# A change to a kernel

A Trainium2 kernel in Tile. Each change is traced through the code before it is run; then its result is given, and at the end why.

## The inputs

From the reference program:

~~~python
kernel_name = 'mk_conv_preact_d4_conv_nchw128_4a3cc7'
~~~

The reference program's inputs, by name, type and shape:

~~~text
x: float32 [8, 128, 64, 64]
L0_conv_conv_w: float32 [64, 64, 3, 3]
L0_conv_conv_b: float32 [64]
L0_conv_expand_w: float32 [64, 128]
L0_conv_concat_w: float32 [128, 64]
L0_conv_concat_b: float32 [64]
L0_conv_ln_g: float32 [64]
L0_conv_ln_b: float32 [64]
L0_conv_in_w: float32 [64, 256]
L0_conv_in_b: float32 [256]
L0_conv_conv1d_w: float32 [3, 128]
L0_conv_conv1d_b: float32 [128]
L0_conv_xproj_w: float32 [128, 36]
L0_conv_dt_w: float32 [4, 128]
L0_conv_dt_b: float32 [128]
L0_conv_A_log: float32 [128, 16]
L0_conv_D_ssm: float32 [128]
L0_conv_out_w: float32 [128, 64]
L0_conv_out_b: float32 [64]
L1_conv_w_down: float32 [128, 128, 9]
L1_conv_w_up: float32 [128, 128, 9]
L1_conv_w_right: float32 [128, 128, 9]
L1_conv_w_left: float32 [128, 128, 9]
L2_conv_w1: float32 [128, 128, 5, 1]
L2_conv_w3: float32 [128, 1, 3, 1]
L2_conv_w4: float32 [128, 3, 1, 8]
L3_conv_offset_w: float32 [27, 128, 3, 3]
L3_conv_offset_b: float32 [27]
L3_conv_dcn_w: float32 [128, 128, 3, 3]
L3_conv_dcn_b: float32 [128]
L3_conv_gamma: float32 [128]
L3_conv_beta: float32 [128]
~~~

## The kernel

This version passes the check below. Parts that the changes do not touch are left out, as marked.

~~~python
from contextlib import ExitStack
import numpy as np
import concourse.bass as bass
import concourse.tile as tile
from concourse import mybir
from concourse._compat import with_exitstack
from concourse.masks import make_identity
F32 = mybir.dt.float32
I32 = mybir.dt.int32
AF = mybir.ActivationFunctionType
ALU = mybir.AluOpType
PSUM = bass.MemoryType.PSUM
DRAM = bass.MemoryType.DRAM
P = 128
B, C, H, W = 8, 128, 64, 64
HW = H * W
NB2 = B // 2
GC, D, DI, N, R, KC = 64, 64, 128, 16, 4, 3
T = 512
TR = T // W
NCH = HW // T
KK = 9
SIDE = H + 3
SX = W + 4
NT = HW // P
@with_exitstack
def conv_preact_kernel(ctx: ExitStack, tc: tile.TileContext, a: dict, out: bass.AP):
# ... lines 28 to 30 left out
    const = ctx.enter_context(tc.tile_pool(name="const", bufs=1))
    dram = ctx.enter_context(tc.tile_pool(name="dram", bufs=1, space=DRAM))
    ident = const.tile([P, P], F32, name="ident")
    make_identity(nc, ident)
    gmat = const.tile([P, P], F32, name="gmat")
    nc.gpsimd.memset(gmat, 0.25)
    gview = gmat.rearrange("p (g q) -> p g q", q=4)
    nc.gpsimd.affine_select(
        out=gview, in_=gview, pattern=[[-4, 32], [0, 4]], compare_op=ALU.is_ge,
        fill=0.0, base=0, channel_multiplier=1,
    )
    nc.gpsimd.affine_select(
        out=gview, in_=gview, pattern=[[4, 32], [0, 4]], compare_op=ALU.is_ge,
        fill=0.0, base=3, channel_multiplier=-1,
    )
    eps = const.tile([P, 1], F32, name="eps")
    nc.gpsimd.memset(eps, 1e-5)
    x1d = [dram.tile([C, HW], F32, name=f"x1d{b}") for b in range(B)]
    x2d = [dram.tile([C, HW], F32, name=f"x2d{b}") for b in range(B)]
    od = [dram.tile([C, HW], F32, name=f"od{b}") for b in range(B)]
    x3d = [dram.tile([C, HW], F32, name=f"x3d{b}") for b in range(B)]
# ... lines 52 to 90 stand in the diff
def layer0(tc, a, ident, gmat, x_in, x1d, norm1):
    nc = tc.nc
    CH = 2 * T
    CR = CH // W
    NCK = HW // CH
    with ExitStack() as ctx:
        wp = ctx.enter_context(tc.tile_pool(name="l0w", bufs=1))
        w2 = ctx.enter_context(tc.tile_pool(name="l0", bufs=2))
        pu = ctx.enter_context(tc.tile_pool(name="l0u", bufs=2, space=PSUM))
        pdt = ctx.enter_context(tc.tile_pool(name="l0dt", bufs=1, space=PSUM))
        py = ctx.enter_context(tc.tile_pool(name="l0y", bufs=1, space=PSUM))
        pg = ctx.enter_context(tc.tile_pool(name="l0g", bufs=1, space=PSUM))
        def load(name, shape, *parts):
            t = wp.tile(shape, F32, name=name)
# ... lines 105 to 112 left out
        xproj_w = load("xproj_w", [DI, R + 2 * N], (ALL, a["xproj_w"]))
# ... lines 114 to 124 left out
        a_neg = load("a_neg", [DI, N], (ALL, a["A_log"]))
# ... lines 126 to 129 left out
        with tc.manual_schedule():
            nc.scalar.preload_act_table_set("exp_and_others")
            nc.vector.tensor_add(out_b, out_b, concat_b)
            eps = wp.tile([P, 1], F32, name="eps0")
            nc.gpsimd.memset(eps, 1e-5)
            def ps_g(name):
                return pg.tile([P, T], F32, tag="g", name=name)
            avg = wp.tile([P, P], F32, name="avg")
# ... lines 138 to 142 left out
            ec = wp.tile([D, D], F32, name="ec")
            nc.vector.tensor_copy(ec, ps[LO, 0:D])
            row = wp.tile([D, 1], F32, name="row")
            nc.vector.reduce_sum(row, ec, axis=mybir.AxisListType.X)
            nc.vector.tensor_scalar_mul(row, row, -1.0 / D)
            ecc = wp.tile([D, D], F32, name="ecc")
# ... lines 149 to 151 left out
            cbc = wp.tile([P, 1], F32, name="cbc")
# ... lines 153 to 160 left out
            w_k = wp.tile([P, KC, DI], F32, name="w_k")
# ... lines 162 to 164 left out
            b_xc = wp.tile([DI, KC], F32, name="b_xc")
# ... lines 166 to 168 left out
            nc.vector.tensor_scalar(b_xc, b_xc, in_b[:, 0:1], c1_b, ALU.mult, ALU.add)
            ps = ps_g("ps_dt")
            nc.tensor.matmul(ps[:, 0:DI], lhsT=xdt_t, rhs=dt_w, start=True, stop=True)
            w_dt = wp.tile([DI, DI], F32, name="w_dt")
            nc.vector.tensor_copy(w_dt, ps[:, 0:DI])
            w_bc = wp.tile([DI, 2, 8, N], F32, name="w_bc")
            for i in range(2):
                nc.vector.tensor_copy(
                    w_bc[:, i], xproj_w[:, R + i * N : R + (i + 1) * N].unsqueeze(1).to_broadcast([DI, 8, N])
# ... lines 178 to 180 left out
            quad = wp.tile([P, 32], F32, name="quad")
            nc.vector.tensor_copy(quad, ident[:, 0:32])
            for j in range(1, 4):
                nc.vector.tensor_add(quad, quad, ident[:, 32 * j : 32 * j + 32])
            m_u = wp.tile([P, 4, 8, N], F32, name="m_u")
            nc.vector.tensor_copy(
                m_u, quad.rearrange("p (r d) -> p r d", d=8).unsqueeze(3).to_broadcast([P, 4, 8, N])
            )
            m_dt = wp.tile([P, 4, 8, N], F32, name="m_dt")
            nc.vector.tensor_mul(
                m_dt, m_u, a_neg.unsqueeze(1).unsqueeze(1).to_broadcast([P, 4, 8, N])
            )
            m_y = wp.tile([P, 4, 32], F32, name="m_y")
# ... lines 194 to 202 left out
            def norm_product(mv, gm, name):
                ps = ps_g("ps_gn")
                nc.tensor.matmul(ps[:, 0:1], lhsT=gmat, rhs=mv[:, 0:1], start=True, stop=True)
# ... lines 206 to 208 left out
                nc.vector.scalar_tensor_tensor(
                    dm[:, 1:2], dm[:, 0:1], dm[:, 0:1], mv[:, 1:2], ALU.mult, ALU.add
                )
                ps = ps_g("ps_gv")
                nc.tensor.matmul(ps[:, 0:1], lhsT=gmat, rhs=dm[:, 1:2], start=True, stop=True)
                nc.vector.tensor_copy(dm[:, 2:3], ps[:, 0:1])
                return dm[:, 2:3]
            total = B * NCK
# ... lines 217 to 220 left out
            def logs(halves):
                for e, ln in halves:
                    nc.scalar.activation(ln, e, AF.Ln, bias=1.0)
                for v, _ in variances:
                    nc.scalar.activation(v, v, AF.Ln, bias=eps)
                nc.scalar.preload_act_table_set("exp_and_others")
                for v, rs in variances:
                    nc.scalar.activation(rs, v, AF.Exp, scale=-0.5)
                variances.clear()
            def at(when, what):
                events.setdefault(when, []).append(what)
            def plan_stats(b, t0):
                st = w2.tile([P, 8, 6], F32, name="st0")
                def part(i):
                    xs = w2.tile([P, T], F32, name="x_st")
                    nc.sync.dma_start(xs, x_in[b][:, i * T : (i + 1) * T])
                    at_next = lambda: nc.vector.bn_stats(st[:, i, :], xs)
                    return at_next
                def done():
                    mv = w2.tile([P, 2], F32, name="mv0")
                    nc.vector.bn_aggr(mv, st.rearrange("p a s -> p (a s)"))
                    gm = w2.tile([P, 1], F32, name="gm0")
                    rs = w2.tile([P, 1], F32, name="rs0")
                    variances.append((norm_product(mv, gm, "n0"), rs))
                    norm0[b] = gm, rs
                for i in range(8):
                    box = {}
                    at(t0 + 2 * i, lambda i=i, box=box: box.update(f=part(i)))
                    at(t0 + 2 * i + 3, lambda box=box: box["f"]())
                at(t0 + 20, done)
            def plan_chunk(c):
                b, g = c // NCK, c % NCK
                r0 = g * CR
                t0 = 16 * c
                s = S[c] = {}
                lo, hi = max(0, r0 - 1), min(H, r0 + CR + 1)
                first = lo - (r0 - 1)
                n_rows = hi - lo
                def load_x():
                    s["xr"] = w2.tile([P, CR + 2, W], F32, name="xr", bufs=4)
                    nc.sync.dma_start(
                        s["xr"][:, first : first + n_rows, :], x_in[b].rearrange("p (r w) -> p r w", w=W)[:, lo:hi, :]
                    )
                def normalize():
                    gm, rs = norm0[b]
                    s["xn"] = w2.tile([P, CR + 2, W], F32, name="xn", bufs=4)
                    sl = slice(first, first + n_rows)
                    nc.vector.tensor_scalar(s["xn"][:, sl, :], s["xr"][:, sl, :], gm, rs, ALU.subtract, ALU.mult)
                def half_x(h, rows=LO):
                    return s["xn"][rows, 1 + 8 * h : 9 + 8 * h, :].rearrange("p r w -> p (r w)")
                def t_product():
                    ps = ps_g("ps_t")
                    for h, sl in enumerate((LO, HI)):
# ... lines 274 to 276 left out
                    nc.scalar.activation(s["sq"], ps, AF.Square, bias=cbc)
                    nc.scalar.activation(s["tc"], ps, AF.Identity, bias=cbc)
                def t_var():
                    ps = ps_g("ps_var")
                    nc.tensor.matmul(ps, lhsT=avg, rhs=s["sq"], start=True, stop=True)
                    nc.scalar.copy(s["sq"], ps)
# ... lines 283 to 325 left out
                def v_exp():
                    nc.scalar.activation(s["e"], s["e"], AF.Exp, scale=-1.0)
# ... lines 328 to 330 left out
                def v_round():
                    s["w"] = w2.tile([DI, 2, T], F32, name="w", bufs=1)
                    nc.vector.tensor_scalar(s["w"], s["e"], 1.0, 1.0, ALU.add, ALU.subtract)
# ... lines 334 to 342 left out
                def bc_product(i, h):
# ... lines 344 to 349 left out
                    nc.scalar.copy(s["bc", h][:, i], ps)
                def y_gate(h):
                    y = s["y", h] = w2.tile([DI, T], F32, name="y", bufs=3)
                    nc.vector.scalar_tensor_tensor(y, s["xc"][:, h], d_ssm, s["ps_y", h], ALU.mult, ALU.add)
# ... lines 354 to 357 left out
                def conv_taps(ks):
# ... lines 359 to 361 left out
                    for k in ks:
                        dy, dx = k // 3 - 1, k % 3 - 1
                        for h, sl in enumerate((HI, LO)):
                            q0 = r0 + 8 * h
                            o0, o1 = max(0, -(q0 + dy)), min(TR, H - q0 - dy)
                            c0, c1 = max(0, -dx), min(W, W - dx)
                            nc.tensor.matmul(
                                s["ps_c"].rearrange("p (r w) -> p r w", w=W)[sl, o0:o1, c0:c1],
                                lhsT=conv[HI, k, :],
                                rhs=s["xn"][HI, 1 + 8 * h + o0 + dy : 1 + 8 * h + o1 + dy, c0 + dx : c1 + dx],
                                start=(k == 4), stop=(k == taps[-1]),
                            )
                    if taps[-1] in ks:
                        for h, sl in enumerate((HI, LO)):
                            nc.scalar.activation(
                                s["res"][HI, h], s["ps_c"][sl], AF.Relu, bias=conv_b[sl]
                            )
                def y_product():
                    ps = ps_g("ps_o")
                    for h, sl in enumerate((LO, HI)):
                        nc.tensor.matmul(ps[sl], lhsT=ec, rhs=half_x(h), start=True, stop=False)
                    for h, sl in enumerate((LO, HI)):
                        nc.tensor.matmul(ps[sl], lhsT=out_w, rhs=s["y", h], start=False, stop=True)
                    for h, sl in enumerate((LO, HI)):
                        nc.scalar.activation(s["res"][LO, h], ps[sl], AF.Relu, bias=out_b[sl])
                def out_add():
# ... lines 388 to 391 left out
                    nc.sync.dma_start(x1d[b][:, g * CH : (g + 1) * CH], res)
                def out_stats():
                    if g == 0:
                        s["st"] = w2.tile([P, 8, 6], F32, name="st1")
                    else:
                        s["st"] = S[c - 1]["st"]
                    for h in range(2):
                        nc.vector.bn_stats(s["st"][:, 2 * g + h, :], s["res"][:, h])
                def out_norm():
                    mv = w2.tile([P, 2], F32, name="mv1")
                    nc.vector.bn_aggr(mv, s["st"].rearrange("p a s -> p (a s)"))
                    variances.append((norm_product(mv, norm1[:, b, 0:1], "n1"), norm1[:, b, 1:2]))
                def also(f, *args):
                    return lambda: f(*args)
                at(t0 - 33, load_x)
                at(t0 - 27, normalize)
                at(t0 - 25, t_product)
                at(t0 - 24, t_var)
                if c == 0:
                    at(t0 - 39, also(logs, []))
                    at(t0 - 23, also(logs, []))
                at(t0 - 21, t_norm)
                at(t0 - 19, t_edge)
                for h in range(2):
                    at(t0 - 16 + h, also(xs_product, h))
                    at(t0 - 14 + h, also(z_product, h))
                    at(t0 - 11 + h, also(v_product, h))
                    at(t0 - 6 + 2 * h, also(v_sum, h))
                    for i in range(2):
                        at(t0 - 6 + 2 * h + i, also(bc_product, i, h))
                    at(t0 + 10 + 8 * h, also(y_gate, h))
                    at(t0 + 11 + 8 * h, also(y_mul, h))
                at(t0 - 13, silu)
                at(t0 - 10, v_exp)
                at(t0 - 9, v_round)
                at(t0 - 7, v_log)
                at(t0 + 14, also(conv_taps, taps[0:5]))
                at(t0 + 15, also(conv_taps, taps[5:9]))
                at(t0 + 25, y_product)
                at(t0 + 26, out_add)
                at(t0 + 30, out_stats)
                if g == NCK - 1:
                    at(t0 + 36, out_norm)
            def where(i):
                return i // 16, i // 8 % 2, i // 2 % 4, 2 * (i % 2)
            steps = {}
            def spread(i, ps, mask, src):
                c, h, r, j0 = where(i)
                for j in (0, 1):
                    q = slice(32 * (j0 + j), 32 * (j0 + j) + 32)
                    nc.tensor.matmul(
                        ps[:, j, :],
                        lhsT=mask[q, r].rearrange("p d n -> p (d n)"),
                        rhs=S[c][src][q, h, :],
                        start=True, stop=True,
                    )
            def step_u(i):
                steps[i]["bc"] = pu.tile([P, 2, T], F32, name="u_ps")
                spread(i, steps[i]["bc"], m_u, "u")
            def step_dt(i):
                steps[i] = {"dt": pdt.tile([P, 2, T], F32, name="dt_ps")}
                spread(i, steps[i]["dt"], m_dt, "dt")
            def step_decay(i):
                da = steps[i]["da"] = w2.tile([P, 2, T], F32, name="da", bufs=3)
                nc.scalar.activation(da, steps[i]["dt"], AF.Exp)
            def step_scan(i):
                c, h, r, j0 = where(i)
                s, st = S[c], steps[i]
                if r == 0 and j0 == 0:
                    s["carry", h] = w2.tile([P, 4, 4], F32, name="carry")
                nc.vector.tensor_mul(
                    st["bc"], st["bc"], s["bc", h][:, 0].unsqueeze(1).to_broadcast([P, 2, T])
                )
                hb = st["hb"] = w2.tile([P, 2, T], F32, name="hb", bufs=5)
                for j in (0, 1):
# ... lines 467 to 472 left out
                    nc.vector.tensor_tensor_scan(
                        hb[:, j, :], st["da"][:, j, :], st["bc"][:, j, :], start, ALU.mult, ALU.add
                    )
            def step_carry(i):
                c, h, r, j0 = where(i)
                nc.scalar.copy(S[c]["carry", h][:, r, j0 : j0 + 2], steps[i]["hb"][:, :, T - 1])
            def step_weigh(i):
                c, h, r, j0 = where(i)
                hb = steps[i]["hb"]
                nc.gpsimd.tensor_mul(hb, hb, S[c]["bc", h][:, 1].unsqueeze(1).to_broadcast([P, 2, T]))
            def round_sum(i):
# ... lines 484 to 486 left out
                for j in range(4):
                    nc.tensor.matmul(
                        S[c]["ps_y", h][32 * j : 32 * j + 32, :],
                        lhsT=m_y[:, r, :],
                        rhs=steps[i + j // 2]["hb"][:, j % 2, :],
# ... lines 492 to 498 left out
            for i in range(min(events), n_steps + 60):
# ... lines 500 to 502 left out
                    step_dt(i + 2)
                if 0 <= i - 1 < n_steps:
                    step_carry(i - 1)
                if 0 <= i + 2 < n_steps:
                    step_decay(i + 2)
                if 0 <= i < n_steps:
                    step_scan(i)
                if 0 <= i - 1 < n_steps:
                    step_weigh(i - 1)
                for what in events.pop(i, ()):
                    what()
                if i % 2 and 0 <= i - 3 < n_steps:
                    round_sum(i - 3)
            logs([])
# ... lines 517 to 562 stand in the diff
    nc.vector.bn_aggr(mv, st.rearrange("p a s -> p (a s)"))
    ps = psum.tile([P, T], F32, tag=tag, name="gn_ps")
    nc.tensor.matmul(ps[:, 0:1], lhsT=gmat, rhs=mv[:, 0:1], start=True, stop=True)
    n = pool.tile([P, 4], F32, name="gn", bufs=4)
    gm, rs, shift, dm = (n[:, i : i + 1] for i in range(4))
    nc.vector.tensor_copy(gm, ps[:, 0:1])
    nc.vector.tensor_sub(dm, mv[:, 0:1], gm)
    nc.vector.scalar_tensor_tensor(rs, dm, dm, mv[:, 1:2], ALU.mult, ALU.add)
    nc.tensor.matmul(ps[:, 1:2], lhsT=gmat, rhs=rs, start=True, stop=True)
    nc.scalar.activation(rs, ps[:, 1:2], AF.Sqrt, bias=eps)
# ... lines 573 to 589 stand in the diff
        self.tc, self.ident, self.gmat, self.eps = tc, ident, gmat, eps
        self.x2d, self.x3d, self.tables, self.norm2 = x2d, x3d, tables, norm2
        self.w2, self.pp = w2, pp
        nc = self.nc = tc.nc
        self.w1 = wp.tile([P, 5, P], F32, name="w1")
        nc.sync.dma_start(self.w1, a["w1"])
        self.w3 = wp.tile([P, 3], F32, name="w3")
        nc.sync.dma_start(self.w3, a["w3"])
        w4s = wp.tile([P, 3, 8], F32, name="w4s")
        nc.sync.dma_start(w4s, a["w4"])
        self.w4 = wp.tile([P, 3, P], F32, name="w4")
        for k in range(3):
            nc.vector.tensor_copy(
                self.w4[:, k, :].rearrange("p (i g) -> p i g", g=8),
                w4s[:, k, :].unsqueeze(1).to_broadcast([P, 16, 8]),
            )
        self.offw = wp.tile([P, KK, 32], F32, name="offw")
        nc.vector.memset(self.offw, 0.0)
        nc.sync.dma_start(self.offw[:, :, 0 : 3 * KK], a["offset_w"])
        self.offb = wp.tile([P, 1], F32, name="offb")
        nc.vector.memset(self.offb, 0.0)
        for j in range(4):
            nc.sync.dma_start(self.offb[32 * j : 32 * j + 3 * KK], a["offset_b"])
        base_i = w2.tile([P, NT, 3, 3, 2], I32, tag="fi", name="base_i", bufs=1)
        for half in range(2):
            sl = slice(half * 64, half * 64 + 64)
            nc.gpsimd.iota(
                base_i[sl, :, :, :, 0], pattern=[[2, NT], [1, 3], [0, 3]],
                base=half - 1, channel_multiplier=0,
            )
            nc.gpsimd.iota(
                base_i[sl, :, :, :, 1], pattern=[[0, NT], [0, 3], [1, 3]],
                base=-1, channel_multiplier=1,
# ... lines 623 to 629 stand in the diff
            for x0 in (0, 2 + W):
                nc.sync.dma_start(
                    tab[:, x0 : x0 + 2, :], zero.rearrange("p (x c) -> p x c", x=2)
                )
            for y, c0, c1 in ((0, 0, 2 * C), (1, 0, C), (2 + H, 0, 2 * C)):
                nc.sync.dma_start(tab[y, 2 : 2 + W, c0:c1], zero[0:W, c0:c1])
        self.done = {}
    def plan(self, b):
        nc, w2, pp = self.nc, self.w2, self.pp
        events = {}
        def at(when, f, *args):
            events.setdefault(when, []).append(lambda: f(*args))
        rows = lambda ap: ap.rearrange("p (r w) -> p r w", w=W)
        x2_rows, x3_rows = rows(self.x2d[b]), rows(self.x3d[b])
# ... lines 644 to 655 stand in the diff
            nc.scalar.activation(S["xn", g][:, sl, :], S["x2", g][:, sl, :], AF.Identity, bias=shift, scale=rs)
        def t1_product(g):
            r0 = g * TR
            first, last = (r0 + 1 if g else 0), min(H, r0 + TR + 1)
            t1 = S["t1", g] = w2.tile([P, TR + 2, W], F32, name="t1")
            if g == 0:
                nc.vector.memset(t1[:, 0, :], 0.0)
            else:
                nc.scalar.copy(t1[:, 0:2, :], S["t1", g - 1][:, TR : TR + 2, :])
            if last < r0 + TR + 1:
                nc.vector.memset(t1[:, TR + 1, :], 0.0)
            for a0, a1 in ([(0, 1)] if g == 0 else []) + [(r0 + 1, last)]:
                ps = pp.tile([P, TR, W], F32, tag="l2a", name="ps_t1")
                for k in (2, 0, 1, 3, 4):
                    o0, o1 = max(a0, 2 - k), min(a1, H + 2 - k)
# ... lines 671 to 673 left out
                    nc.tensor.matmul(
                        ps[:, o0 - a0 : o1 - a0, :],
                        lhsT=self.w1[:, k, :],
# ... lines 677 to 680 left out
                nc.scalar.copy(t1[:, a0 - r0 + 1 : a1 - r0 + 1, :], ps[:, 0 : a1 - a0, :])
        def t4_product(g):
            ps = S["t4", g] = pp.tile([P, TR, W], F32, tag="l2b", name="ps_t4")
            for k in (1, 0, 2):
                dx = 2 * (k - 1)
                c0, c1 = max(0, -dx), min(W, W - dx)
                nc.tensor.matmul(
                    ps[:, :, c0:c1],
                    lhsT=self.w4[:, k, :],
                    rhs=S["xn", g][:, 1 : 1 + TR, c0 + dx : c1 + dx],
# ... lines 691 to 693 left out
        def t3_start(g):
            acc = S["acc", g] = pp.tile([P, TR, W], F32, tag="l2a", name="ps_t3")
            nc.scalar.activation(acc, S["t1", g][:, 0:TR, :], AF.Identity, scale=self.w3[:, 0:1])
        def t3_gate(g):
            acc, t1, t4 = S["acc", g], S["t1", g], S["t4", g]
            nc.vector.scalar_tensor_tensor(acc, t1[:, 1 : 1 + TR, :], self.w3[:, 1:2], acc, ALU.mult, ALU.add)
            t3 = w2.tile([P, TR, W], F32, name="t3")
            nc.vector.scalar_tensor_tensor(t3, t1[:, 2 : 2 + TR, :], self.w3[:, 2:3], acc, ALU.mult, ALU.add)
            nc.vector.tensor_mul(t4, t3, t4)
            nc.vector.tensor_add(t3, S["x2", g][:, 1 : 1 + TR, :], t4)
            S["x3", g] = t3.rearrange("p r w -> p (r w)")
            nc.sync.dma_start(self.x3d[b][:, g * T : (g + 1) * T], S["x3", g])
        def x3_stats(g):
            if g == 0:
                S["st"] = w2.tile([P, NCH, 6], F32, name="st3")
            nc.vector.bn_stats(S["st"][:, g, :], S["x3", g])
        def x3_norm_stats():
            S["n3"] = group_norm(self.tc, w2, pp, self.gmat, self.eps, S["st"], "l2a")
        HR = H // 2
        def x3_load(u):
            r0 = u * HR
            lo, hi = max(0, r0 - 1), min(H, r0 + HR + 1)
            S["x3h"] = w2.tile([P, HR + 2, W], F32, name="x3h", bufs=1)
            S["at"] = slice(lo - (r0 - 1), hi - (r0 - 1))
            if u:
                nc.vector.memset(S["x3h"][:, HR + 1, :], 0.0)
            nc.sync.dma_start(S["x3h"][:, S["at"], :], x3_rows[:, lo:hi, :])
        def x3_norm():
            rs, shift = S["n3"]
            v = S["x3h"][:, S["at"], :]
            nc.scalar.activation(v, v, AF.Identity, bias=shift, scale=rs)
        def tokens(t0):
            tab = self.tables[b].rearrange("(y x) c -> x y c", x=SX)
            tok = w2.tile([P, 4, 2, C], F32, name="tok")
            for j0 in (0, 2):
                ps = pp.tile([P, 2, 2, P], F32, tag="l2a", name="ps_tok")
                for j in range(2):
                    for dy in range(2):
                        r = 1 + 2 * ((t0 + j0 + j) % (NT // 2)) + dy
                        nc.tensor.transpose(
                            ps[:, j, dy, :], S["x3h"][:, r : r + 2, :].rearrange("p r w -> p (r w)"), self.ident
                        )
                nc.scalar.copy(tok[:, j0 : j0 + 2], ps)
            y0 = 2 * t0 + 2
            for r in range(2):
                nc.sync.dma_start(
                    tab[2 : 2 + W, y0 + r : y0 + r + 7 : 2, :],
                    tok[r * W : (r + 1) * W].rearrange("p j d c -> p j (d c)"),
                )
            if t0 == 0:
                nc.sync.dma_start(tab[2 : 2 + W, 1, C:], tok[0:W, 0, 0, :])
        def offsets(ks, u):
            if 4 in ks:
                S["off"] = pp.tile([P, TR, W], F32, tag="l2b", name="ps_off")
            for k in ks:
                dy, dx = k // 3 - 1, k % 3 - 1
                c0, c1 = max(0, -dx), min(W, W - dx)
                for j in range(4):
                    r0 = u * HR + j * TR
                    o0, o1 = max(0, -(r0 + dy)), min(TR, H - r0 - dy)
                    i0 = 1 + j * TR + dy
                    nc.tensor.matmul(
                        S["off"][32 * j : 32 * j + 32, o0:o1, c0:c1],
                        lhsT=self.offw[:, k, :],
                        rhs=S["x3h"][:, i0 + o0 : i0 + o1, c0 + dx : c1 + dx],
                        start=(k == 4),
# ... lines 760 to 766 stand in the diff
                nc.tensor.transpose(
                    ps[:, m].rearrange("p j o -> p (j o)"), omc[:, m * P : (m + 1) * P], self.ident
                )
            if u == 0:
                S["om"] = w2.tile([P, NT, 3 * KK], F32, name="om", bufs=1)
            om = S["om"][:, u * 16 : u * 16 + 16, :].rearrange("p (j m) o -> p m j o", m=4)
            for m in range(4):
                nc.scalar.copy(om[:, m], ps[:, m, :, 0 : 3 * KK])
# ... lines 775 to 782 stand in the diff
            nc.vector.tensor_scalar(pos, pos, -2.0, float(H), ALU.max, ALU.min)
            S["mask"] = w2.tile([P, NT, KK], F32, name="mask", bufs=1)
            nc.scalar.activation(S["mask"], S["om"][:, :, 2 * KK :], AF.Sigmoid)
        def floors():
            fi = w2.tile([P, NT, 2 * KK], I32, name="fi", bufs=1)
# ... lines 788 to 794 stand in the diff
            nc.vector.tensor_sub(S["pos"], S["pos"], S["fl"])
            nc.vector.tensor_scalar(S["up"], S["pos"], -1.0, 1.0, ALU.mult, ALU.add)
            S["wgt"] = w2.tile([P, NT, KK, 4], F32, name="wgt")
            S["idx"] = w2.tile([P, NT, KK], I32, name="idx")
            fy, fx = yx(S["fl"])
            lin = S["lin"] = w2.tile([P, NT, KK], F32, name="lin", bufs=1)
            nc.vector.scalar_tensor_tensor(lin, fy, float(SX), fx, ALU.mult, ALU.add)
            nc.vector.tensor_scalar_add(S["idx"], lin, float(2 * SX + 2))
        def weights(dy):
            lo, hi = S["up"], S["pos"]
            nc.vector.tensor_mul(S["lin"], S["mask"], yx((lo, hi)[dy])[0])
            for dx, w in enumerate((lo, hi)):
                nc.vector.tensor_mul(S["wgt"][:, :, :, 2 * dx + dy], S["lin"], yx(w)[1])
            if dy:
# ... lines 809 to 815 stand in the diff
            at(t + 2, t3_start, g)
            at(t + 3, t3_gate, g)
            at(t + 5, x3_stats, g)
        at(36, x3_load, 0)
        at(39, x3_norm_stats)
        for u in range(2):
            t = 44 + 16 * u
            if u:
                at(t - 1, x3_load, u)
            at(t, x3_norm)
            for i in range(4):
                at(t + 3 + 2 * i, tokens, 16 * u + 4 * i)
            for i, ks in enumerate(((4, 0, 1), (2, 3, 5), (6, 7, 8))):
                at(t + 4 + 2 * i, offsets, ks, u)
            at(t + 11, offsets_out, u)
        at(74, positions)
        at(76, floors)
        at(78, fractions)
        at(80, weights, 0)
        at(82, weights, 1)
# ... lines 836 to 861 stand in the diff
                out=got[:, k, :, :].rearrange("p q c -> p (q c)"),
                out_offset=None,
                in_=tab,
                in_offset=bass.IndirectOffsetOnAxis(ap=idx[:, t, k0 + k : k0 + k + 1], axis=0),
            )
        for k in range(G3):
            for q in (2, 3):
                nc.scalar.activation(
                    got[:, k, q, :], got[:, k, q, :], AF.Identity, scale=wgt[:, t, k0 + k, q : q + 1]
                )
        prod = self.pr_pool.tile([P, 2, T], F32, name="prod")
# ... lines 873 to 898 stand in the diff
        nc.scalar.activation(o, ps, AF.Identity, bias=self.dcn_b)
        if t0 % 4:
            self.later(2, self.store, b, t0 // 4, self.out)
# ... lines 902 to 910 stand in the diff
def finish(tc, a, eps, od, x3d, y_out, st, wp):
    nc = tc.nc
    E = 2 * T
    gamma = wp.tile([P, 1], F32, name="gamma")
    nc.sync.dma_start(gamma, a["gamma"])
    beta = wp.tile([P, 1], F32, name="beta")
    nc.sync.dma_start(beta, a["beta"])
    mv = wp.tile([P, 2], F32, name="bn_mv")
    nc.vector.bn_aggr(mv, st.rearrange("p a s -> p (a s)"))
    sc = wp.tile([P, 1], F32, name="bn_sc")
    nc.scalar.activation(sc, mv[:, 1:2], AF.Sqrt, bias=eps)
    nc.vector.reciprocal(sc, sc)
    nc.vector.tensor_mul(sc, sc, gamma)
    with tc.tile_pool(name="l3e", bufs=4) as ep:
        for b in range(B):
            for g in range(HW // E):
                s = slice(g * E, (g + 1) * E)
                x3 = ep.tile([P, E], F32, name="x3")
                nc.sync.dma_start(x3, x3d[b][:, s])
                v = ep.tile([P, E], F32, name="o_in")
                nc.sync.dma_start(v, od[b][:, s])
                nc.vector.tensor_scalar(v, v, mv[:, 0:1], sc, ALU.subtract, ALU.mult)
                nc.scalar.activation(v, v, AF.Identity, bias=beta)
# ... lines 934 to 936 left out
def layouts(i):
    col = lambda v: v.reshape(-1, 1)
    return {
        "x": i["x"],
        "conv_w": i["L0_conv_conv_w"].transpose(1, 2, 3, 0).reshape(GC, 9, GC),
        "conv_b": col(i["L0_conv_conv_b"]),
        "expand_t": i["L0_conv_expand_w"].transpose(1, 0),
        "concat_w": i["L0_conv_concat_w"],
        "concat_b": col(i["L0_conv_concat_b"]),
        "ln_g": col(i["L0_conv_ln_g"]),
        "ln_b": col(i["L0_conv_ln_b"]),
# ... lines 948 to 951 left out
        "conv1d_b": col(i["L0_conv_conv1d_b"]),
# ... lines 953 to 955 left out
        "dt_b": col(i["L0_conv_dt_b"]),
        "A_log": i["L0_conv_A_log"],
        "D_ssm": col(i["L0_conv_D_ssm"]),
        "out_w": i["L0_conv_out_w"],
        "out_b": col(i["L0_conv_out_b"]),
        "w_down": i["L1_conv_w_down"].transpose(1, 2, 0),
        "w_up": i["L1_conv_w_up"].transpose(1, 2, 0),
        "w_right": i["L1_conv_w_right"].transpose(1, 2, 0),
        "w_left": i["L1_conv_w_left"].transpose(1, 2, 0),
        "w1": i["L2_conv_w1"].reshape(C, C, 5).transpose(1, 2, 0),
        "w3": i["L2_conv_w3"].reshape(C, 3),
        "w4": i["L2_conv_w4"].reshape(C, 3, 8),
        "offset_w": i["L3_conv_offset_w"].reshape(3 * KK, C, KK).transpose(1, 2, 0),
        "offset_b": col(i["L3_conv_offset_b"]),
        "dcn_w": i["L3_conv_dcn_w"].reshape(C, C, KK).transpose(1, 2, 0),
        "dcn_b": col(i["L3_conv_dcn_b"]),
        "gamma": col(i["L3_conv_gamma"]),
        "beta": col(i["L3_conv_beta"]),
    }
def kernel(**inputs):
# ... lines 976 to 983 left out
    out = nc.dram_tensor("out", (B, C, H, W), F32, kind="ExternalOutput").ap()
# ... lines 985 to 987 left out
~~~

## The check

Each version is built for the chip and then run in the instruction-level simulator with its race detector on. The run must end, and the outputs must be finite and agree with the reference within bounds. A version can fail by a data race, a semaphore race, a deadlock, NaN or inf, wrong values, a read of memory that it has not written, or a refusal by the build. The simulator fills memory that was never written with NaN and refuses most reads of bytes that still belong to an earlier tile. Tile gives a tile its slot at its first write; tiles of one tag take their slots in the order in which the code first writes them, while other ready work may be reordered; a deadlock over slots is found when the kernel is built.

## Change 1, to the kernel above

~~~diff
--- before.py
+++ after.py
@@ -52,39 +52,60 @@
     tables = [dram.tile([SIDE * SX, 2 * C], F32, name=f"table{b}") for b in range(B)]
     norm1 = const.tile([P, B, 2], F32, name="norm1")
     layer0(tc, a, ident, gmat, x_in, x1d, norm1)
-    norm2 = {}
-    with tc.tile_pool(name="x", bufs=1) as xp, tc.tile_pool(name="l1", bufs=2) as w2, tc.tile_pool(
-        name="l1ps", bufs=4, space=PSUM
-    ) as pp, tc.manual_schedule():
-        X = [xp.tile([P, HW, NB2], F32, name=f"X{i}") for i in range(2)]
-        for i in range(2):
-            run(load_x(tc, w2, x1d, norm1, X[i], i))
-        run(propagate(tc, a, w2, pp, X))
-        for b in range(B):
-            st = w2.tile([P, NCH, 6], F32, name="st2")
-            run(residual(tc, w2, x1d, x2d, X[b // NB2], b, st))
-            norm2[b] = group_norm(tc, w2, pp, gmat, eps, st, "ps_gn")
-            keep = const.tile([P, 2], F32, name=f"norm2_{b}")
-            for i in range(2):
-                nc.vector.tensor_copy(keep[:, i : i + 1], norm2[b][i])
-            norm2[b] = keep[:, 0:1], keep[:, 1:2]
+    A, Z = range(NB2), range(NB2, B)
+    norm2 = const.tile([P, B, 2], F32, name="norm2")
     st = const.tile([P, B * NCH, 6], F32, name="bn_st")
-    with tc.tile_pool(name="l2w", bufs=1) as wp, tc.tile_pool(name="l2", bufs=2) as w2, tc.tile_pool(
-        name="l3", bufs=2) as w3, tc.tile_pool(name="l2ps", bufs=1, space=PSUM) as p2, tc.tile_pool(
-        name="l3ps", bufs=2, space=PSUM
-    ) as p3, tc.tile_pool(name="l3pr", bufs=1, space=PSUM) as pr, tc.manual_schedule():
+    with tc.tile_pool(name="x", bufs=1) as xp, tc.tile_pool(name="l1", bufs=2) as w1, tc.tile_pool(
+        name="l2w", bufs=1
+    ) as wp, tc.tile_pool(name="l2", bufs=2) as w2, tc.tile_pool(name="l3", bufs=2) as w3, tc.tile_pool(
+        name="l12ps", bufs=1, space=PSUM
+    ) as p2, tc.tile_pool(name="l3ps", bufs=2, space=PSUM) as p3, tc.tile_pool(
+        name="l3pr", bufs=1, space=PSUM
+    ) as pr, tc.manual_schedule():
+        X = xp.tile([P, HW, NB2], F32, name="X")
+        bank = p2.tile([P, T], F32, name="bank")
+        ps_l1 = bank[:, 0 : W * NB2].rearrange("p (w b) -> p w b", b=NB2)
+        ps_o = bank[:, W * NB2 :]
+        add = lambda i, b: residual(tc, w1, p2, gmat, eps, x1d, x2d, X, i, b, norm2)
+        run(load_x(tc, w1, x1d, norm1, X, A))
         two = Layer2(tc, a, ident, gmat, eps, x2d, x3d, tables, norm2, wp, w2, p2)
-        three = Layer3(tc, a, ident, tables, od, st, wp, w3, p3, pr)
+        three = Layer3(tc, a, ident, tables, od, st, wp, w3, p3, pr, ps_o)
+        run(propagate(tc, a, w1, ps_l1, X))
+        run(add(0, A[0]))
+        N = two.TICKS
         plans = {}
         for b in range(B):
             for when, what in two.plan(b).items():
-                plans.setdefault(b * two.TICKS + when, []).extend(what)
-        for n in range(min(plans), (B + 1) * two.TICKS):
-            b, i = n // two.TICKS - 1, n % two.TICKS
+                plans.setdefault(b * N + when, []).extend(what)
+        ahead = []
+        def spread(thread, steps, first, last):
+            ahead.append((thread, steps, first, last))
+        for i in (1, 2, 3):
+            spread(add(i, A[i]), NCH + 1, 12 * i - 12, 12 * i)
+        spread(load_x(tc, w1, x1d, norm1, X, Z), NB2 * NCH, 36, 52)
+        n_l1 = 4 * (H - 1)
+        L1A, L1Z = 56, NB2 * N - 28
+        spread(add(0, Z[0]), NCH + 1, L1Z, L1Z + 16)
+        for i in (1, 2, 3):
+            spread(add(i, Z[i]), NCH + 1, L1Z + 16 * i, L1Z + 16 * i + 16)
+        step = propagate(tc, a, w1, ps_l1, X)
+        taken = {}
+        for n in range(min(plans), (B + 1) * N):
+            b, i = n // N - 1, n % N
+            l1 = [(min(max(m - L1A, 0), L1Z - L1A) * n_l1) // (L1Z - L1A) for m in (n, n + 1)]
+            l1 = l1[1] - l1[0]
+            if l1:
+                next(step)
             if b >= 0:
-                three.tick(b, i, two.done[b])
+                three.tick(b, i, two.done[b], 1 if n < L1Z else 2)
+            if l1:
+                next(step)
             for f in plans.pop(n, ()):
                 f()
+            for k, (thread, steps, first, last) in enumerate(ahead):
+                while first <= n and taken.get(k, 0) < -(-steps * min(n + 1 - first, last - first) // (last - first)):
+                    taken[k] = taken.get(k, 0) + 1
+                    next(thread)
         while three.late:
             three.tick()
     finish(tc, a, eps, od, x3d, y_out, st, const)
@@ -517,46 +538,41 @@
 def run(thread):
     for _ in thread:
         pass
-def load_x(tc, pool, x1d, norm1, X, group):
+def load_x(tc, pool, x1d, norm1, X, batches):
     nc = tc.nc
-    E = 2 * T
-    for i in range(NB2):
-        b = group * NB2 + i
+    for i, b in enumerate(batches):
         gm, rs = norm1[:, b, 0:1], norm1[:, b, 1:2]
         shift = pool.tile([P, 1], F32, name="shift")
         nc.vector.scalar_tensor_tensor(shift, gm, -1.0, rs, ALU.mult, ALU.mult)
-        for s in range(0, HW, E):
-            x = pool.tile([P, E], F32, name="x1_in", bufs=4)
-            nc.sync.dma_start(x, x1d[b][:, s : s + E])
-            nc.scalar.activation(X[:, s : s + E, i], x, AF.Identity, bias=shift, scale=rs)
-        yield
-def propagate(tc, a, wp, psum, X):
+        for s in range(0, HW, T):
+            x = pool.tile([P, T], F32, name="x1", bufs=4)
+            nc.sync.dma_start(x, x1d[b][:, s : s + T])
+            nc.scalar.activation(X[:, s : s + T, i], x, AF.Identity, bias=shift, scale=rs)
+            yield
+def propagate(tc, a, wp, ps, X):
     nc = tc.nc
     K, PAD = 9, 4
     for name in ("w_down", "w_up", "w_right", "w_left"):
-        w = wp.tile([P, K, P], F32, tag="w_dir", name=name, bufs=2)
+        w = wp.tile([P, K, P], F32, tag="w_dir", name=name, bufs=1)
         nc.sync.dma_start(w, a[name])
-        if name in ("w_down", "w_up"):
-            views = [v.rearrange("p (h w) b -> p h w b", w=W) for v in X]
-        else:
-            views = [v.rearrange("p (h w) b -> p w h b", w=W) for v in X]
+        order = "p (h w) b -> p h w b" if name in ("w_down", "w_up") else "p (h w) b -> p w h b"
+        v = X.rearrange(order, w=W)
         reverse = name in ("w_up", "w_left")
         for s in range(1, H):
             cur = H - 1 - s if reverse else s
             prev = cur + 1 if reverse else cur - 1
-            for v in views:
-                ps = psum.tile([P, W, NB2], F32, name="ps_l1")
-                for k in [PAD] + [k for k in range(K) if k != PAD]:
-                    c0, c1 = max(0, PAD - k), min(W, W + PAD - k)
-                    nc.tensor.matmul(
-                        ps[:, c0:c1, :],
-                        lhsT=w[:, k, :],
-                        rhs=v[:, prev, c0 + k - PAD : c1 + k - PAD, :],
-                        start=(k == PAD),
-                        stop=(k == K - 1),
-                    )
-                nc.vector.scalar_tensor_tensor(v[:, cur], ps, 0.0, v[:, cur], ALU.max, ALU.add)
-                yield
+            for k in [PAD] + [k for k in range(K) if k != PAD]:
+                c0, c1 = max(0, PAD - k), min(W, W + PAD - k)
+                nc.tensor.matmul(
+                    ps[:, c0:c1, :],
+                    lhsT=w[:, k, :],
+                    rhs=v[:, prev, c0 + k - PAD : c1 + k - PAD, :],
+                    start=(k == PAD),
+                    stop=(k == K - 1),
+                )
+            yield
+            nc.vector.scalar_tensor_tensor(v[:, cur], ps, 0.0, v[:, cur], ALU.max, ALU.add)
+            yield
 def group_norm(tc, pool, psum, gmat, eps, st, tag):
     nc = tc.nc
     mv = pool.tile([P, 2], F32, name="gn_mv")
@@ -573,17 +589,21 @@
     nc.vector.reciprocal(rs, rs)
     nc.vector.scalar_tensor_tensor(shift, gm, -1.0, rs, ALU.mult, ALU.mult)
     return rs, shift
-def residual(tc, pool, x1d, x2d, X, b, st):
+def residual(tc, pool, psum, gmat, eps, x1d, x2d, X, i, b, norm2):
     nc = tc.nc
+    st = pool.tile([P, NCH, 6], F32, name="st2")
     for g in range(NCH):
         s = slice(g * T, (g + 1) * T)
-        x1 = pool.tile([P, T], F32, name="x1", bufs=4)
-        nc.sync.dma_start(x1, x1d[b][:, s])
-        x2 = pool.tile([P, T], F32, name="x2", bufs=4)
-        (nc.vector if g % 2 else nc.gpsimd).tensor_add(x2, x1, X[:, s, b % NB2])
-        nc.sync.dma_start(x2d[b][:, s], x2)
-        nc.vector.bn_stats(st[:, g, :], x2)
+        x = pool.tile([P, T], F32, name="x1", bufs=4)
+        nc.sync.dma_start(x, x1d[b][:, s])
+        nc.gpsimd.tensor_add(x, x, X[:, s, i])
+        nc.sync.dma_start(x2d[b][:, s], x)
+        nc.vector.bn_stats(st[:, g, :], x)
         yield
+    norm = group_norm(tc, pool, psum, gmat, eps, st, "l2a")
+    for k in range(2):
+        nc.vector.tensor_copy(norm2[:, b, k : k + 1], norm[k])
+    yield
 class Layer2:
     TICKS = 96
     def __init__(self, tc, a, ident, gmat, eps, x2d, x3d, tables, norm2, wp, w2, pp):
@@ -623,7 +643,7 @@
             )
         self.base = wp.tile([P, NT, 2 * KK], F32, name="base")
         nc.vector.tensor_copy(self.base, base_i.rearrange("p t i j c -> p t (i j c)"))
-        zero = wp.tile([SIDE, 4 * C], F32, name="zero")
+        zero = w2.tile([SIDE, 4 * C], F32, tag="x3h", name="zero", bufs=1)
         nc.vector.memset(zero, 0.0)
         for b in range(B):
             tab = tables[b].rearrange("(y x) c -> y x c", x=SX)
@@ -644,12 +664,12 @@
         S = {}
         def x2_load(g):
             lo, hi = max(0, g * TR - 1), min(H, g * TR + TR + 3)
-            S["x2", g] = w2.tile([P, TR + 4, W], F32, name="x2", bufs=3)
+            S["x2", g] = w2.tile([P, TR + 4, W], F32, name="x2")
             at_ = lo - (g * TR - 1)
             nc.sync.dma_start(S["x2", g][:, at_ : at_ + hi - lo, :], x2_rows[:, lo:hi, :])
             S["in", g] = lo, hi, at_
         def x2_norm(g):
-            rs, shift = self.norm2[b]
+            rs, shift = (self.norm2[:, b, i : i + 1] for i in range(2))
             lo, hi, at_ = S["in", g]
             S["xn", g] = w2.tile([P, TR + 4, W], F32, name="xn2")
             sl = slice(at_, at_ + hi - lo)
@@ -760,7 +780,7 @@
                         stop=(k == KK - 1),
                     )
         def offsets_out(u):
-            omc = w2.tile([P, T], F32, name="omc", bufs=1)
+            omc = w2.tile([P, T], F32, tag="t3", name="omc")
             nc.scalar.activation(omc, S["off"].rearrange("p r w -> p (r w)"), AF.Identity, bias=self.offb)
             ps = pp.tile([P, 4, 4, 32], F32, tag="l2a", name="ps_om")
             for m in range(4):
@@ -775,8 +795,8 @@
         def yx(ap):
             v = ap.rearrange("p t (k c) -> p t k c", c=2)
             return v[:, :, :, 0], v[:, :, :, 1]
-        def tile18(name):
-            return w2.tile([P, NT, 2 * KK], F32, name=name, bufs=1)
+        def tile18(name, tag=None):
+            return w2.tile([P, NT, 2 * KK], F32, tag=tag or name, name=name, bufs=1)
         def positions():
             pos = S["pos"] = tile18("pos")
             nc.vector.tensor_add(pos, S["om"][:, :, 0 : 2 * KK], self.base)
@@ -788,7 +808,7 @@
             nc.vector.tensor_copy(fi, S["pos"])
             fl = S["fl"] = tile18("fl")
             nc.vector.tensor_copy(fl, fi)
-            up = S["up"] = tile18("up")
+            up = S["up"] = tile18("up", "fi")
             nc.vector.tensor_tensor(up, fl, S["pos"], ALU.is_gt)
             nc.vector.tensor_sub(fl, fl, up)
         def fractions():
@@ -809,7 +829,7 @@
                 self.done[b] = S["idx"], S["wgt"]
         for g in range(NCH):
             t = 4 * g
-            at(t - 6, x2_load, g)
+            at(t - 4, x2_load, g)
             at(t - 2, x2_norm, g)
             at(t, t1_product, g)
             at(t + 1, t4_product, g)
@@ -836,26 +856,27 @@
         return events
 class Layer3:
     PAIR, G3, WT = 2, 3, 16
-    def __init__(self, tc, a, ident, tables, od, st, wp, w2, pp, pr_pool):
+    def __init__(self, tc, a, ident, tables, od, st, wp, w2, pp, pr_pool, ps_o):
         nc = self.nc = tc.nc
         self.ident, self.tables, self.od, self.st = ident, tables, od, st
-        self.w2, self.pp, self.pr_pool = w2, pp, pr_pool
+        self.w2, self.pp, self.pr_pool, self.ps_o = w2, pp, pr_pool, ps_o
         self.dcn_w = wp.tile([P, KK, P], F32, name="dcn_w")
         nc.sync.dma_start(self.dcn_w, a["dcn_w"])
         self.dcn_b = wp.tile([P, 1], F32, name="dcn_b")
         nc.sync.dma_start(self.dcn_b, a["dcn_b"])
+        self.samp = {}
         self.late = {}
         self.n = 0
     def later(self, ticks, f, *args):
         self.late.setdefault(self.n + ticks, []).append(lambda: f(*args))
-    def gather(self, b, t, k0, idx, wgt):
+    def gather(self, b, t, k0, idx, wgt, halves):
         nc, G3 = self.nc, self.G3
         if k0 == 0 and t % self.WT == 0:
             self.wps = self.pp.tile([P, self.WT, KK, 2], F32, name="wps", bufs=1)
             nc.scalar.copy(self.wps, wgt[:, t : t + self.WT, :, 0:2])
-        if k0 == 0 and t % self.PAIR == 0:
-            self.samp = self.w2.tile([P, KK, self.PAIR * P], F32, name="samp")
-        got = self.w2.tile([P, G3, 4, C], F32, name="got", bufs=7)
+        if t % self.PAIR == 0:
+            self.samp[k0] = self.w2.tile([P, G3, self.PAIR * P], F32, name="samp", bufs=4)
+        got = self.w2.tile([P, G3, 4, C], F32, name="got", bufs=6)
         tab = self.tables[b]
         for k in range(G3):
             nc.gpsimd.indirect_dma_start(
@@ -873,26 +894,32 @@
         prod = prod[:, :, 0 : G3 * C].rearrange("p q (k c) -> p k q c", c=C)
         w = self.wps[:, t % self.WT, k0 : k0 + G3, :]
         nc.vector.tensor_mul(prod, got[:, :, 0:2, :], w.unsqueeze(3).to_broadcast([P, G3, 2, C]))
-        nc.vector.tensor_add(got[:, :, 0:2, :], prod, got[:, :, 2:4, :])
-        self.later(1, self.turn, got, self.samp, k0, t % self.PAIR * P)
-        if k0 + G3 == KK and t % self.PAIR == self.PAIR - 1:
-            self.later(3, self.convolve, b, t + 1 - self.PAIR, self.samp)
-    def turn(self, got, samp, k0, col):
+        if halves == 2:
+            nc.vector.tensor_add(got[:, :, 0:2, :], prod, got[:, :, 2:4, :])
+        else:
+            nc.vector.tensor_add(prod[:, :, 0, :], prod[:, :, 0, :], got[:, :, 2, :])
+            nc.vector.tensor_add(got[:, :, 1, :], prod[:, :, 1, :], got[:, :, 3, :])
+            nc.vector.tensor_add(got[:, :, 0, :], prod[:, :, 0, :], got[:, :, 1, :])
+        self.later(1, self.turn, halves, got, self.samp[k0], t % self.PAIR * P)
+        if t % self.PAIR == self.PAIR - 1:
+            self.later(2, self.convolve, b, t + 1 - self.PAIR, k0, self.samp[k0])
+    def turn(self, halves, got, samp, col):
         nc = self.nc
         ps = self.pp.tile([P, self.G3, P], F32, name="ps_s")
         for k in range(self.G3):
-            for q in range(2):
+            for q in range(halves):
                 nc.tensor.matmul(
-                    ps[:, k, :], lhsT=got[:, k, q, :], rhs=self.ident, start=(q == 0), stop=(q == 1)
+                    ps[:, k, :], lhsT=got[:, k, q, :], rhs=self.ident, start=(q == 0), stop=(q == halves - 1)
                 )
-        nc.scalar.copy(samp[:, k0 : k0 + self.G3, col : col + P], ps)
-    def convolve(self, b, t0, samp):
-        nc, N2 = self.nc, self.PAIR * P
-        ps = self.pp.tile([P, N2], F32, name="ps_o", bufs=1)
-        for k in range(KK):
+        nc.scalar.copy(samp[:, :, col : col + P], ps)
+    def convolve(self, b, t0, k0, samp):
+        nc, N2, ps = self.nc, self.PAIR * P, self.ps_o
+        for k in range(k0, k0 + self.G3):
             nc.tensor.matmul(
-                ps, lhsT=self.dcn_w[:, k, :], rhs=samp[:, k, :], start=(k == 0), stop=(k == KK - 1)
+                ps, lhsT=self.dcn_w[:, k, :], rhs=samp[:, k - k0, :], start=(k == 0), stop=(k == KK - 1)
             )
+        if k0 + self.G3 < KK:
+            return
         if t0 % 4 == 0:
             self.out = self.w2.tile([P, T], F32, name="o_out")
         o = self.out[:, t0 % 4 * P : t0 % 4 * P + N2]
@@ -902,9 +929,9 @@
     def store(self, b, g, out):
         self.nc.sync.dma_start(self.od[b][:, g * T : (g + 1) * T], out)
         self.nc.vector.bn_stats(self.st[:, b * NCH + g, :], out)
-    def tick(self, b=None, i=0, data=None):
+    def tick(self, b=None, i=0, data=None, halves=2):
         if b is not None:
-            self.gather(b, i // 3, i % 3 * self.G3, *data)
+            self.gather(b, i // 3, i % 3 * self.G3, *data, halves)
         for f in self.late.pop(self.n, ()):
             f()
         self.n += 1
~~~

### Trace

1. The diff, in its order.
- Main body: the two tile-pool blocks become one `tc.manual_schedule()` block. One `X` replaces two, `norm2` becomes a const tile, and `bank` is split into `ps_l1` and `ps_o`. `spread(...)` and `step` interleave layer 1 with layers 2 and 3.
- `load_x`: pieces of `T`, tag "x1", a yield per piece.
- `propagate`: one PSUM view `ps`, `w_dir` at bufs=1, a yield between the matmuls and the vector write.
- `residual`: in-place GpSimd add, then `group_norm(..., "l2a")` in pool `l12ps`.
- Layer2: `zero` takes tag "x3h", `x2` drops to 2 slots and loads at t-4, `omc` takes tag "t3", `up` takes tag "fi".
- Layer3: `samp` is split per k0 with 4 slots, `got` drops to 6, `prod` gets a `halves` path, and `convolve` runs in three parts into `ps_o`.

2. SBUF bytes per partition.
- X: 4096*4*4 = 65536.
- l1: w_dir 4608, x1 8192, st2 384, small tiles about 90, giving 13272.
- l2w: 2560+12+96+1536+1152+4+2304+4608+4 = 12276.
- l2: fi 2304, x3h 8704, x2 6144, xn2 6144, t1 5120, t3 4096, st3 384, tok 8192, om 3456, pos 2304, mask 1152, fl 2304, wgt 9216, idx 2304, lin 1152, gn about 200, giving about 63176.
- l3: samp 12288, got 36864, o_out 4096, giving 53248.
- const: about 2692.
- The sum is about 210200. The Trainium skill's SBUF page leaves about 208 KiB = 212992 usable. About 2.7 KB remain, which covers 32-byte padding of the few small tiles. It fits, narrowly.

3. PSUM banks: `bank` 1, l2a 1, l2b 1, wps 1 (288 fp32), ps_s 2, prod 2 (1024 fp32). The total is 8 of 8. `GpSimd.tensor_add(x, x, X[:, s, i])` has only SBUF operands, so it is legal.

4. Are the smaller rotations too small?
- `x2` for g is loaded at 4g-4 and last read by `t3_gate` at 4g+3. Load g+2 comes at 4g+4, so 2 slots suffice.
- `fi` is read by `tensor_copy(fl, fi)` before `up` is first written under the same tag. `up` is last read by `weights` at 82, before the next plan's tick 76.
- `zero` is consumed in the constructor, before any `x3h`.
- `samp` for k0=0 is created at even t and used through two ticks after odd t (offsets 0 to 5). Creations fall at 0, 1, 2 and then 6, 7, 8. The fourth creation at 6 has a free slot, and the fifth at 7 follows the convolve at 5.
- These close.

5. Who writes `norm2` before `x2_norm`? Batch 0 comes from `run(add(0, A[0]))`. Batch 1 needs it at n=94 and its thread ends by n=11. Batch 4 needs it at n=382; its thread starts at L1Z = 4*96-28 = 356 and ends by 371. Batch 5 is due by 387 and needed at 478. This closes on `spread(add(0, Z[0]), NCH + 1, L1Z, L1Z + 16)`.

6. X reuse: batches 1 to 3 are read by residuals at n=0..35. `load_x(..., Z)` runs in 36..51, and the first `next(step)` comes no earlier than 56. The l1 count is 252 line steps over 300 ticks, two yields each: matmuls, then the vector update. The order holds.

7. The l2a tag has one slot. Its new user is `residual`, through `ps = psum.tile([P, T], F32, tag=tag, name="gn_ps")`. Can it fall between another l2a tile's first write and its last read? The multi-tick l2a tile is `acc`. `t3_start` writes it at 4g+2, and `t3_gate` reads it at 4g+3.
- Thread k=0 is `add(1, 1)`, with steps=9, first=0, last=12. The count is ceil(9*(n+1)/12).
- n=0: 1 step. n=5: ceil(4.5)=5. n=9: ceil(7.5)=8. n=10: ceil(8.25)=9.
- The first 8 `next` calls stop at the 8 yields of the g loop. The ninth, at n=10, runs `group_norm`.

8. What does plan b=0 hold at n=10? 4g+2=10 gives g=2, so `t3_start(2)` runs in tick 10. `for f in plans.pop(n, ())` precedes the `ahead` loop in the tick. The code order is therefore: ScalarE writes `acc` in the l2a slot; `group_norm` asks for `gn_ps` with tag l2a and its PE matmul writes it; and only at n=11 does `t3_gate(2)` read `acc`.

9. Does anything free the slot earlier? `acc` is released after all its accessors, and `t3_gate` uses it in both of its scalar_tensor_tensor calls. The `gn_ps` matmul waits for that release. After the matmul in code order, `nc.vector.tensor_copy(gm, ps[:, 0:1])` sits on VectorE ahead of the `t3_gate` instructions, also on VectorE. The block is under `tc.manual_schedule()`, taken here as keeping the written order per engine. VectorE then waits for PE, PE waits for the slot, and the slot waits for a later VectorE instruction. That is a cycle.

10. Is tick 10 a unique accident?
- `add(2, 2)` reaches its ninth step at n=12+10=22, and 4*5+2=22 is `t3_start(5)`: the same cycle.
- `add(3, 3)` ends at 34, past `t3_gate(7)` at 31: clear.
- In Z, `add(1, Z[1])` ends at 372+14=386=4*96+2, where `t3_start(0)` of batch 4 runs: the cycle again.
- The old code ran every residual before the Layer2 ticks, with "ps_gn" in a 4-buffer pool.

11. The shared bank: `ps_l1` takes columns 0..255 and `ps_o` takes 256..511. A convolution group opens with `start=(k == 0)` at one tick and continues with k=3..5 and k=6..8 in the next two. From n=96 to 355 most ticks (252 of 300) issue `start=(k == PAD)` into the same bank and quadrants between those parts. The Trainium skill's PSUM page says `first_mm` clears the written bits of the whole 2 KiB bank over the quadrants written, so an open group's next matmul overwrites its partial sum. On a chip, taps 0..2, and often 3..5, would be lost: finite wrong values. Semaphores do not cure this.

12. The reverse direction in that bank: all nine `ps_l1` matmuls are issued within one `next(step)`. A later `ps_o` start clears only bits, and the vector update reads intact data. That side closes.

13. The `halves == 1` path: q0 and q1 of `prod` are added to `got` q2 and q3, then summed into q0. Each instruction has at most one PSUM input, and `turn` uses q=0 with start and stop both true. It is sound.

14. Weighing: two faults stand. The written-bit clobber would show only in a run. The l2a cycle at n=10 is fixed by the code order under the manual schedule and is met while slots are assigned at build. The remaining doubt is whether the manual schedule could lift `t3_gate` ahead of `group_norm`. The forecast is a deadlock over the l2a slot.

Verdict before the run: it deadlocks (chance of passing: 4 in 100).

### Result

The version deadlocked.

~~~text
DeadlockException: Deadlock detected!
Tile gn_ps_15732 (needed by I-15733, InstMatmult from kernel.py::581) is waiting for a slot of tag 'l2a' of pool 'l12ps' (bufs=1); all of that tag's slots are held by ps_t3_15726.
If the tiles on a line above must be live at the same time, raise bufs= for their tag or give some of them another tag.
  line 1012, in kernel: with tile.TileContext(nc) as tc:
~~~

## Trying a fix

Steps 7 to 10 found this: `gn_ps_15732`, needed by I-15733, waits for the single `l2a` slot of `l12ps`, held by `ps_t3_15726`. Tick 402 (18 modulo 96) also collides. Starting and gating `acc` in one tick cures all. Step 11's clobbered group is mended too.

~~~diff
--- before.py
+++ after.py
@@ -834,5 +834,5 @@
             at(t, t1_product, g)
             at(t + 1, t4_product, g)
-            at(t + 2, t3_start, g)
+            at(t + 3, t3_start, g)
             at(t + 3, t3_gate, g)
             at(t + 5, x3_stats, g)
@@ -902,6 +902,6 @@
             nc.vector.tensor_add(got[:, :, 0, :], prod[:, :, 0, :], got[:, :, 1, :])
         self.later(1, self.turn, halves, got, self.samp[k0], t % self.PAIR * P)
-        if t % self.PAIR == self.PAIR - 1:
-            self.later(2, self.convolve, b, t + 1 - self.PAIR, k0, self.samp[k0])
+        if k0 + G3 == KK and t % self.PAIR == self.PAIR - 1:
+            self.later(2, self.convolve, b, t + 1 - self.PAIR, dict(self.samp))
     def turn(self, halves, got, samp, col):
         nc = self.nc
@@ -913,12 +913,10 @@
                 )
         nc.scalar.copy(samp[:, :, col : col + P], ps)
-    def convolve(self, b, t0, k0, samp):
-        nc, N2, ps = self.nc, self.PAIR * P, self.ps_o
-        for k in range(k0, k0 + self.G3):
+    def convolve(self, b, t0, samp):
+        nc, G3, N2, ps = self.nc, self.G3, self.PAIR * P, self.ps_o
+        for k in range(KK):
             nc.tensor.matmul(
-                ps, lhsT=self.dcn_w[:, k, :], rhs=samp[:, k - k0, :], start=(k == 0), stop=(k == KK - 1)
+                ps, lhsT=self.dcn_w[:, k, :], rhs=samp[k - k % G3][:, k % G3, :], start=(k == 0), stop=(k == KK - 1)
             )
-        if k0 + self.G3 < KK:
-            return
         if t0 % 4 == 0:
             self.out = self.w2.tile([P, T], F32, name="o_out")
~~~

No `l2a` tile now stays live across ticks, and all nine `convolve` taps run without a `ps_l1` start between them. At relative tick 7 the three captured `samp` tiles plus the next pair's first one need four slots, exactly the four present. No buffer is added. The narrow SBUF total of about 210200 bytes and faults hidden behind the deadlock remain the risks, but the other rotations recount as safe. Chance of passing: 84 in 100.

The patched version passed the check.

The run confirms that the two mends together pass the check; the patched version was not run on a chip. The patch's count of four `samp` slots needed at relative tick 7 is wrong. `convolve` was queued at tick 5 and runs in tick 7 before the `turn` queued at tick 6, and that `turn` makes the first write of the next pair's first tile. By the slot rule three slots would be enough there, so the four present are safe with one to spare. The patch cures the `l2a` cycle. No run tested the `convolve` hunk alone, so the clobbered group that it mends rests on step 11. Given up are the tick between `t3_start` and `t3_gate`, and the split of `convolve` into three parts, which now issues its nine taps in one tick.

## Why change 1 failed

The check's slot rule, together with the written order that `tc.manual_schedule()` keeps on VectorE, decides the case: a tile takes its slot at its first write, tiles of one tag are first written in code order, and a slot is free only after the holder's last use, which here stands on VectorE behind the `tensor_copy` that waits for the `gn_ps` matmul. Before the change, `residual` and its group norm ran in a separate block ahead of Layer2, with PSUM tiles from pool `l1ps`, so its norm tile could never meet an `acc`.

On a chip. The build stops while the instructions are being ordered, so no program exists and nothing reaches a chip.

The trace in hindsight. The forecast was right. Steps 7 to 9 decided it: the ninth step at n=10, `t3_start(2)` in the same tick, and the gate one tick later. Step 9 rested on an assumption, `taken here as keeping the written order`, about the manual schedule; the result agrees with it. Step 10's list leaves out `add(2, Z[2])`, whose ninth step at 402 = 384+18 meets `t3_start(4)`. Step 11 gives the wrong count for its range: 252 of 300 holds for ticks 56 to 355, and from n=96 to 355 it is 219 of 260 ticks. Its conclusion does not change.

Step 11 names a second fault, which the failing version never reached because the build stopped first. The patched version no longer has it, since all nine taps of `convolve` are issued together with no `ps_l1` start between them. No run showed it, so that part of the trace stays untested.

To carry over. When work that allocates from a one-slot tag is interleaved by tick with another stage under `tc.manual_schedule()`, compute the exact tick of its allocating step and check that no tile of that tag is then between its first write in one tick and its last read in a later one.
